# A change to a kernel

A Trainium2 kernel in raw Bass for eight cores. Each change is traced through the code before it is run; then its result is given, and at the end why.

## The inputs

From the reference program:

~~~python
kernel_name = 'mk_seq_preln_d1_jaxref_2048_50e964'
def setup_inputs(seed: int = 0):
    np.random.seed(seed)
    _w = jnp.asarray
    def _L0_attn_setup():
        import jax, jax.numpy as jnp
        import numpy as np
        EPS = 1e-06
        def rms_norm(x, weight):
            xf = x.astype(jnp.float32)
            normed = xf * jax.lax.rsqrt(jnp.mean(xf * xf, axis=-1, keepdims=True) + EPS)
            return normed.astype(x.dtype) * weight
        B, S, E = (2, 4096, 2048)
        H, D, M = (16, 128, 1024)
        key = jax.random.key(seed)
        ks = jax.random.split(key, 8)
        std = 0.02
        return {'query_input': jax.random.normal(ks[0], (B, S, E), dtype=jnp.float32), 'W_in': jax.random.normal(ks[1], (H * D, E), dtype=jnp.float32) * std, 'W_q': jax.random.normal(ks[2], (D, D), dtype=jnp.float32) * std, 'W_k': jax.random.normal(ks[3], (D, D), dtype=jnp.float32) * std, 'W_v': jax.random.normal(ks[4], (D, D), dtype=jnp.float32) * std, 'stored_patterns': jax.random.normal(ks[5], (H, M, D), dtype=jnp.float32) * std, 'norm_query_w': jnp.ones((E,), dtype=jnp.float32), 'norm_retrieved_w': jnp.ones((H * D,), dtype=jnp.float32), 'beta': jnp.asarray(1.0, dtype=jnp.float32)}
    _L0_attn_in = _L0_attn_setup()
    def _L0_ffn_setup():
        import jax, jax.numpy as jnp
        import numpy as np
        HIDDEN = 2048
        INTER = 8192
        B, S = (4, 1024)
        def _qmatmul(x, w_int8, scale):
            y = jnp.einsum('bsh,ho->bso', x, w_int8.astype(x.dtype))
            return y * scale
        key = jax.random.key(seed)
        ks = jax.random.split(key, 7)
        x = jax.random.normal(ks[0], (B, S, HIDDEN), dtype=jnp.float32)
        w_gate = jax.random.randint(ks[1], (HIDDEN, INTER), -128, 128, dtype=jnp.int32).astype(jnp.int8)
        w_up = jax.random.randint(ks[2], (HIDDEN, INTER), -128, 128, dtype=jnp.int32).astype(jnp.int8)
        w_down = jax.random.randint(ks[3], (INTER, HIDDEN), -128, 128, dtype=jnp.int32).astype(jnp.int8)
        s_gate = jax.random.uniform(ks[4], (INTER,), dtype=jnp.float32) * 0.02 + 0.001
        s_up = jax.random.uniform(ks[5], (INTER,), dtype=jnp.float32) * 0.02 + 0.001
        s_down = jax.random.uniform(ks[6], (HIDDEN,), dtype=jnp.float32) * 0.02 + 0.001
        return {'x': x, 'w_gate': w_gate, 'w_up': w_up, 'w_down': w_down, 's_gate': s_gate, 's_up': s_up, 's_down': s_down}
    _L0_ffn_in = _L0_ffn_setup()
    _d = {
        "L0_attn_query_input": _L0_attn_in["query_input"],
        "L0_attn_W_in": _L0_attn_in["W_in"],
        "L0_attn_W_q": _L0_attn_in["W_q"],
        "L0_attn_W_k": _L0_attn_in["W_k"],
        "L0_attn_W_v": _L0_attn_in["W_v"],
        "L0_attn_stored_patterns": _L0_attn_in["stored_patterns"],
        "L0_attn_norm_query_w": _L0_attn_in["norm_query_w"],
        "L0_attn_norm_retrieved_w": _L0_attn_in["norm_retrieved_w"],
        "L0_attn_beta": _L0_attn_in["beta"],
        "L0_ffn_w_gate": _L0_ffn_in["w_gate"],
        "L0_ffn_w_up": _L0_ffn_in["w_up"],
        "L0_ffn_w_down": _L0_ffn_in["w_down"],
        "L0_ffn_s_gate": _L0_ffn_in["s_gate"],
        "L0_ffn_s_up": _L0_ffn_in["s_up"],
        "L0_ffn_s_down": _L0_ffn_in["s_down"],
    }
    _x0 = _d["L0_attn_query_input"]
    _d["L0_attn_query_input"] = jax.random.normal(jax.random.fold_in(jax.random.key(seed), 1), (2, 4096, 2048), dtype=_x0.dtype)
    del _x0
    return _d
~~~

## The kernel

This version passes the check below. Parts that the changes do not touch are left out, as marked.

~~~python
import numpy as np
from contextlib import ExitStack
import concourse.bass as bass
import concourse.mybir as mybir
from concourse.bass_utils import run_bass_kernel_spmd
F32 = mybir.dt.float32
BF16 = mybir.dt.bfloat16
I8 = mybir.dt.int8
I32 = mybir.dt.int32
U8 = mybir.dt.uint8
AF = mybir.ActivationFunctionType
ALU = mybir.AluOpType
NCORE = 8
T = 1024
NT = 8
HT = 512
E = 2048
EC = 16
H = 16
D = 128
M = 1024
MC = 8
II = 8192
IC = 64
NQ = 4
EPS_LN = 1e-5
EPS_RMS = 1e-6
# ... lines 28 to 32 left out
O_A = 84480
O_NS = 117248
O_PAT = 125440
O_FUSE = 0
O_SG = 131072
O_NQT = 133632
O_X = 166400
O_T3 = 182784
O_WR = 184832
O_W = 193024
ARENA = 209408
N_HALF = 14
class Lane:
    def __init__(self, sem):
        self.sem = sem
# ... lines 48 to 50 left out
    def wait(self, *toks):
        for tok in toks:
            if tok is None:
                continue
            sem, val = tok
            if self.seen.get(id(sem), 0) >= val:
                continue
            self.seen[id(sem)] = val
            self.ops.append(lambda En, s=sem, v=val: En.wait_ge(s, v))
    def do(self, fn, *toks):
        self.wait(*toks)
        self.ops.append(fn)
    def tick(self, fn, *toks):
        self.wait(*toks)
        self.n += 1
        self.ops.append(lambda En, fn=fn, s=self.sem: fn(En).then_inc(s, 1))
        return (self.sem, self.n)
class Slot:
    def __init__(self, sem):
        self.sem = sem
        self.n = 0
    def dma(self, lane, dst, src, *toks):
        lane.wait(*toks)
        self.n += 16
        lane.ops.append(lambda En, d=dst, s=src, h=self.sem: En.dma_start(out=d, in_=s).then_inc(h, 16))
        return (self.sem, self.n)
def _build_nc():
    nc = bass.Bass("TRN2", target_bir_lowering=False)
    def din(name, shape, dt):
        return nc.dram_tensor(name, shape, dt, kind="ExternalInput").ap()
    x_d = din("x", [NT, 128, E], F32)
    win_d = din("winT", [H, 128, E], F32)
    mats_d = din("mats", [128, 512], F32)
    cols_d = din("cols", [128, 1 + EC + 2 * IC], F32)
    patT_d = din("patT", [H, 128, M], F32)
    wr_d = din("wr", [128, E], F32)
    sd_d = din("sd", [128, E], F32)
    wg_d = din("wg", [IC, 128, E], I8)
    wu_d = din("wu", [IC, 128, E], I8)
    wd_d = din("wd", [NQ, 16, 128, E], I8)
    out_d = nc.dram_tensor("out", [NT, 128, E], F32, kind="ExternalOutput").ap()
    x1sp_d = nc.dram_tensor("x1sp", [NT, 128, E], F32, kind="ExternalOutput").ap()
    ctx = ExitStack()
    with ctx:
        def sb(name, cols, dt):
            return ctx.enter_context(nc.sbuf_tensor(name, [128, cols], dt))
        AR = sb("arena", ARENA, U8)
        ARb = AR.bitcast(BF16)
        ARf = AR.bitcast(F32)
        mats = sb("mats_s", 512, BF16)
        wk, wq, wvT, ident = [mats[:, i * 128:(i + 1) * 128] for i in range(4)]
        gm = wk
        flag = sb("flag_s", 1, I32)
        cols = sb("cols_s", 1 + EC + 2 * IC, F32)
        beta = cols[:, 0:1]
        nqw = cols[:, 1:1 + EC]
        sgc = cols[:, 1 + EC:1 + EC + IC]
        suc = cols[:, 1 + EC + IC:1 + EC + 2 * IC]
        bsig = sb("bsig_s", 1, F32)
        warm = sb("warm_s", 2, F32)
        rs = sb("rs_s", NT * H, F32)
        bns = sb("bns_s", 2 * 24, F32)
        mv1 = sb("mv1_s", NT * 2, F32)
# ... lines 114 to 119 stand in the diff
        ssq = sb("ssq_s", 3 * NT, F32)
        rq = sb("rq_s", NT, F32)
        mv2 = sb("mv2_s", NT * 2, F32)
        r2 = sb("r2_s", NT, F32)
        n2 = sb("n2_s", NT, F32)
        nwa = sb("nwa_s", 8, F32)
        nwb = sb("nwb_s", 8, F32)
        npa = sb("npa_s", 8, F32)
        npb = sb("npb_s", 8, F32)
        def bv(off, n):
            return ARb[:, off // 2: off // 2 + n]
        def fv(off, n):
            return ARf[:, off // 4: off // 4 + n]
        PS = ctx.enter_context(nc.psum_tensor("PS", [128, 4096], F32))
        PSb = PS.bitcast(BF16)
        def sem(name):
            return ctx.enter_context(nc.semaphore(name))
        pe = Lane(sem("pe"))
        act = Lane(sem("act"))
        dve = Lane(sem("dve"))
        pool = Lane(sem("pool"))
# ... lines 141 to 158 stand in the diff
        def layer(safe):
            bank_free = [[] for _ in range(8)]
            xb = [fv(O_X, 2048), fv(O_X + 8192, 2048), fv(O_A + 16384, 2048), fv(O_A + 24576, 2048)]
# ... lines 162 to 168 stand in the diff
            pj = [bv(O_PJ + i * 1024, 512) for i in range(2)]
            A = bv(O_A, NT * E)
            A3 = A.rearrange("p (j c) -> p j c", c=E)
            nqT = [bv(O_NQT + hf * 16384, 8192).rearrange("p (ec t) -> p ec t", t=HT) for hf in range(2)]
            x1T = nqT
            t3 = fv(O_T3, 512)
            aw = [fv(O_T3, 256), fv(O_T3 + 1024, 256)]
            wr = fv(O_WR, 2048)
# ... lines 177 to 187 stand in the diff
            t_ones = dve.tick(lambda En: En.memset(v3[:, :, D:VW], 1.0))
            slots = [(0, h) for h in range(H)]
            slots += [(1, h) for h in [H - 1] + list(range(8, H - 1)) + list(range(8))]
            NS = len(slots)
            w_heads = []
            w_index = []
            for hf, h in slots:
                if not w_heads or w_heads[-1] != h:
                    w_heads.append(h)
                w_index.append(len(w_heads) - 1)
            e_heads = []
            for hf, h in slots:
                if h not in e_heads:
                    e_heads.append(h)
            t_w = {}
            w_done = {}
            t_pat = {}
            pat_done = {}
            def load_w(n):
                if n < len(w_heads) and n not in t_w:
# ... lines 208 to 214 stand in the diff
                t_wr[1] = s_sc.dma(sp, cols[:, 1 + EC:], cols_d[:, 1 + EC:])
            def newton(dst, src, n, tok, eng):
                def op(f, e=eng):
                    def run():
                        tok[0] = e.tick(f, tok[0])
                    return run
                ops = [op(lambda En: En.tensor_scalar(dst.bitcast(I32), src.bitcast(I32), -0.5, 1597463007.0,
                                                      ALU.mult, ALU.add), dve)]
                if eng is dve:
                    ya, yb = nwa[:, 0:n], nwb[:, 0:n]
                    for _ in range(3):
                        ops += [op(lambda En: En.tensor_tensor(ya, dst, dst, ALU.mult)),
                                op(lambda En: En.scalar_tensor_tensor(yb, ya, -0.5, src, ALU.mult, ALU.mult)),
                                op(lambda En: En.scalar_tensor_tensor(dst, yb, 1.5, dst, ALU.add, ALU.mult))]
                else:
                    ya, yb = npa[:, 0:n], npb[:, 0:n]
                    for _ in range(3):
                        ops += [op(lambda En: En.tensor_tensor(ya, dst, dst, ALU.mult)),
                                op(lambda En: En.tensor_tensor(yb, ya, src, ALU.mult)),
                                op(lambda En: En.tensor_scalar(ya, yb, -0.5, 1.5, ALU.mult, ALU.add)),
                                op(lambda En: En.tensor_tensor(dst, ya, dst, ALU.mult))]
# ... lines 236 to 239 left out
            def moments(xt, k, mv, i0, i1, *toks):
                st = bns[:, k * 24:(k + 1) * 24]
                dve.wait(*toks)
                for i in range(i0, i1):
                    t = dve.tick(lambda En, i=i: En.bn_stats(st[:, i * 6:(i + 1) * 6],
                                                             xt[:, i * 512:(i + 1) * 512]))
                if i1 == 4:
                    t = dve.tick(lambda En: En.bn_aggr(mv, st), t)
                return t
            t_c1 = [None] * NT
# ... lines 250 to 260 stand in the diff
            def ln_shift(j, t):
                return dve.tick(lambda En: En.tensor_scalar(c1[:, 4 * j:4 * j + 1], mv1[:, 2 * j:2 * j + 1],
                                                            r1[:, 2 * j + 1:2 * j + 2], -1.0, ALU.mult, ALU.mult), t)
            t_ic2 = [None, None]
            c13 = c1[:].rearrange("p (j c) -> p j c", c=4)
            mv13 = mv1[:].rearrange("p (j c) -> p j c", c=2)
            r13 = r1[:].rearrange("p (j c) -> p j c", c=2)
            def ln_more(j, n):
                i = slice(j, j + n)
                dve.do(lambda En: En.scalar_tensor_tensor(c13[:, i, 1], mv13[:, i, 0], -1.0, r13[:, i, 0],
                                                          ALU.mult, ALU.mult), (dve.sem, dve.n))
                t = dve.tick(lambda En: En.tensor_scalar(c13[:, i, 2], r13[:, i, 0], 1.0, None, ALU.add))
                t = dve.tick(lambda En: En.reciprocal(ic2[:, i], c13[:, i, 2]), t)
                t_ic2[j // 4] = dve.tick(lambda En: En.scalar_tensor_tensor(e2[:, i], ic2[:, i], EPS_LN, ic2[:, i],
                                                                            ALU.mult, ALU.mult), t)
            t_half = {}
            def ln_apply(j, t_nb, parts=1):
                r, c = r1[:, 2 * j:2 * j + 2], c1[:, 4 * j:4 * j + 4]
                w = E // parts
                for i in range(parts):
                    cs = slice(i * w, (i + 1) * w)
                    t_nqs[j] = pool.tick(lambda En, cs=cs: En.tensor_scalar(ns[j % 2][:, cs], xb[j % 4][:, cs], r[:, 1:2],
                                                                            c[:, 0:1], ALU.mult, ALU.add),
                                         t_nb, t_x[j], nsfree[j % 2])
                    t_half[(j, i * w)] = t_nqs[j]
            def transposed(b, src, k0, n, *toks):
                pb = PSb[:, b * 1024: b * 1024 + n * 128]
                pe.wait(*bank_free[b], *toks)
                for i in range(n):
                    f = lambda En, i=i: En.transpose(pb[:, i * 128:(i + 1) * 128],
                                                     src[:, (k0 + i) * 128:(k0 + i + 1) * 128], ident)
                    if i < n - 1:
                        pe.do(f)
# ... lines 294 to 296 left out
            def nqT_part(j, k0, n, b, eng=dve, between=None):
                pb, t = transposed(b, ns[j % 2], k0, n, t_half.get((j, k0 * 128), t_nqs[j]), t_mats)
                if k0 + n == EC:
                    nsfree[j % 2] = t
                hf, o = j // 4, (j % 4) * 128
                if eng is dve:
                    w3 = nqw[:, k0:k0 + n].unsqueeze(2).to_broadcast([128, n, 128])
                    t = dve.tick(lambda En: En.tensor_tensor(nqT[hf][:, k0:k0 + n, o:o + 128], pb, w3, ALU.mult),
                                 t, t_cols)
                else:
                    act.wait(t)
                    for i in range(n):
                        if between is not None and i == n // 2:
                            between()
                        t = act.tick(lambda En, i=i: En.activation(nqT[hf][:, k0 + i, o:o + 128], pb[:, i, :], AF.Identity,
                                                                   scale=nqw[:, k0 + i:k0 + i + 1]))
                bank_free[b] = [t]
# ... lines 314 to 365 stand in the diff
                act.do(lambda En: En.activation(warm[:, 1:2], warm[:, 0:1], AF.Exp), t_warm[0])
                proj_tiles(0, 2)
                nqT_part(3, 0, 8, 2)
                nqT_part(3, 8, 8, 3)
                proj_tiles(2, 3)
# ... lines 371 to 384 stand in the diff
                    ln_apply(j, ln_shift(j, tk[j][0]))
                for j in range(4, NT):
                    b = 2 + 3 * (j - 4)
                    at(b - 2, 0, lambda j=j: load_late(j))
                    at(b, 3, lambda j=j: stats(j, 0, 2))
                    at(b + 1, 0, lambda j=j: stats(j, 2, 4))
                    at(b + 1, 1, lambda j=j: root(j))
                    at(b + 2, 0, lambda j=j: apply(j))
                    at(b + 2, 2, lambda j=j: nqT_part(j, 0, 8, 6))
                    at(b + 3, 2, lambda j=j: nqT_part(j, 8, 8, 6))
                late = [jobs[k] for k in sorted(jobs)]
                late = [f for fs in late for f in fs]
                sums = []
                for j, s, p in ((0, 9, 0), (1, 9, 3), (2, 12, 0), (3, 12, 3)):
                    sums.append(lambda j=j: squares(j, 0, 0, 8, t_A[0]))
                    at(s, p, sums[-1])
                for j, s, p in ((0, 15, 0), (1, 15, 3), (2, 16, 0), (3, 16, 3)):
                    sums.append(lambda j=j: squares(j, 1, 8, 14, t_A[0]))
                    at(s, p, sums[-1])
                return jobs, late, sums
            t_kT = {}
            tg = [None]
# ... lines 407 to 413 stand in the diff
                                                     start=True, stop=True))
                    dst = kT[:, h * M + c * 512: h * M + (c + 1) * 512]
                    src = bank(b)
                else:
                    for i in range(4):
                        mc = (c - 2) * 4 + i
                        f = lambda En, i=i, mc=mc: En.matmul(bank(b, 128, i * 128), pat[:, mc * 128:(mc + 1) * 128],
                                                             wvT, start=True, stop=True)
                        if i < 3:
                            pe.do(f)
                        else:
                            t = pe.tick(f)
                    g = h * MC + (c - 2) * 4
                    dst = v3[:, g:g + 4, 0:D]
# ... lines 428 to 434 stand in the diff
                    t = dve.tick(lambda En: En.tensor_copy(dst, src), t)
                bank_free[b] = [t]
                (t_kT if c < 2 else t_v).setdefault(h, []).append(t)
            t_pj = {}
            def proj(s, k0, k1):
                hf, h = slots[s]
                n = w_index[s]
                if k0 == 0:
                    pe.wait(t_w[n], *bank_free[6])
                w = wb[n % 4]
                for ec in range(k0, k1):
                    if ec % 8 == 0:
                        pe.wait(*t_nqT[hf][ec])
                    f = lambda En, ec=ec: En.matmul(bank(6), w[:, ec * 128:(ec + 1) * 128], nqT[hf][:, ec, :],
                                                    start=(ec == 0), stop=(ec == EC - 1))
                    if ec < EC - 1:
                        pe.do(f)
                if k1 == EC:
                    projected(s, pe.tick(f))
            def projected(s, t):
# ... lines 455 to 458 left out
                t_pj[s] = dve.tick(lambda En: En.tensor_copy(pj[s % 2], bank(6)), t)
                bank_free[6] = [t_pj[s]]
            def proj_tiles(j0, j1):
                pe.wait(t_w[0])
                for ec in range(EC):
                    if ec % 8 == 0:
                        pe.wait(*t_nqT[0][ec][j0:j1])
                    f = lambda En, ec=ec: En.matmul(bank(6, (j1 - j0) * 128, j0 * 128), wb[0][:, ec * 128:(ec + 1) * 128],
                                                    nqT[0][:, ec, j0 * 128:j1 * 128], start=(ec == 0), stop=(ec == EC - 1))
                    if ec < EC - 1 or j1 < 4:
                        pe.do(f)
# ... lines 470 to 472 left out
            def scores(s, p):
                hf, h = slots[s]
                b = 2 * (p % 2)
                pe.wait(t_pj[s], t_kT[h][p // 2], *bank_free[b], *bank_free[b + 1])
                for i in range(2):
                    mc = 2 * p + i
                    f = lambda En, i=i, mc=mc: En.matmul(bank(b + i), kT[:, h * M + mc * 128: h * M + (mc + 1) * 128],
                                                         pj[s % 2], start=True, stop=True)
                    if i == 0:
                        pe.do(f)
                    else:
                        t = pe.tick(f)
                t = act.tick(lambda En: En.activation(eT[s % 2][:, p * 1024:(p + 1) * 1024], bank(b, 1024), AF.Exp), t)
                bank_free[b] = [t]
                bank_free[b + 1] = [t]
                t_exp[s] = t
            def scores_max(s, p):
# ... lines 490 to 492 left out
                pe.wait(t_pj[s], *t_kT[h], *bank_free[0], *bank_free[1])
# ... lines 494 to 497 left out
                t = dve.tick(lambda En: En.tensor_reduce(warm[:, 0:1], bank(0, 1024), mybir.AxisListType.X, ALU.max),
                             t, (act.sem, act.n))
                t = dve.tick(lambda En: En.tensor_scalar(warm[:, 1:2], warm[:, 0:1], -1.0, None, ALU.mult), t)
                t = act.tick(lambda En: En.activation(scratch, bank(0, 1024), AF.Exp, bias=warm[:, 1:2]),
                             t, (pe.sem, pe.n))
# ... lines 503 to 509 left out
            def values(s, j):
# ... lines 511 to 513 left out
                if j % 2 == 0:
                    pe.wait(*bank_free[b])
# ... lines 516 to 534 left out
            t_spill = [None] * NT
# ... lines 536 to 554 left out
            def rows_g(hf, banks, eng):
                j0 = hf * 4
                js = [j0 + i for i in range(4)]
# ... lines 558 to 564 left out
                def mean():
                    cs = (0, 1, 2) if hf == 0 else (0, 1)
# ... lines 567 to 580 left out
                def weighted(j, c):
                    cs = slice(c * 256, (c + 1) * 256)
                    tok[("w", c % 2)] = pool.tick(lambda En: En.tensor_tensor(aw[c % 2], A3[:, j, cs], wr[:, cs], ALU.mult),
                                                  t_A[hf], t_wr[0], tok.get(("s", c % 2)))
                def summed_w(j, c):
                    x = xg[j % 3]
                    cs = slice(c * 256, (c + 1) * 256)
                    tok[("s", c % 2)] = dve.tick(lambda En: En.scalar_tensor_tensor(
                        x[:, cs], aw[c % 2], rq[:, j:j + 1], x[:, cs], ALU.mult, ALU.add),
                        t_x[j], t_rq[0], tok[("w", c % 2)])
                    if c % 2 == 1:
                        ended(j, c // 2, tok[("s", 1)])
                def summed(j, c):
                    x = xg[j % 3]
                    cs = slice(c * 512, (c + 1) * 512)
                    t = dve.tick(lambda En: En.scalar_tensor_tensor(
                        t3, A3[:, j, cs], rq[:, j:j + 1], wr[:, cs], ALU.mult, ALU.mult), t_rq[0], t_wr[0], tok.get("t3"))
                    tok["t3"] = dve.tick(lambda En: En.tensor_tensor(x[:, cs], x[:, cs], t3, ALU.add), t_x[j], t)
                    ended(j, c, tok["t3"])
                def ended(j, c, t):
                    tok[(j, c)] = t
                    if c == 3:
                        t_spill[j] = s_spill[j].dma(sp, x1sp_d[j], xg[j % 3], t)
                def stats(j, c):
                    x, st, mv = xg[j % 3], bns[:, (j % 2) * 24:(j % 2) * 24 + 24], mv2[:, 2 * j:2 * j + 2]
                    u = u1[:, 2 * j:2 * j + 1]
                    t = dve.tick(lambda En: En.bn_stats(st[:, c * 6:(c + 1) * 6], x[:, c * 512:(c + 1) * 512]), tok[(j, c)])
                    if c == 3:
                        t = dve.tick(lambda En: En.bn_aggr(mv, st), t)
                        tok[j] = [dve.tick(lambda En: En.tensor_scalar(u, mv[:, 1:2], e2[:, j:j + 1], None, ALU.add), t)]
                def root(j, n):
                    u = u1[:, 2 * j:2 * j + 2 * n].rearrange("p (j c) -> p j c", c=2)[:, :, 0]
                    tok[j][0] = tok[j + n - 1][0]
                    run_all(newton(r2[:, j:j + n], u, n, tok[j], eng))
                    mv = mv2[:, 2 * j:2 * j + 2 * n].rearrange("p (j c) -> p j c", c=2)[:, :, 0]
                    def shift():
                        t = dve.tick(lambda En: En.scalar_tensor_tensor(n2[:, j:j + n], mv, -1.0, r2[:, j:j + n],
                                                                        ALU.mult, ALU.mult), tok[j][0])
                        for i in range(n):
                            tok[j + i] = [t]
                    return shift
                def x1n(j):
                    t_x1n[j] = act.tick(lambda En: En.activation(ns[j % 2], xg[j % 3], AF.Identity,
                                                                 bias=n2[:, j:j + 1], scale=r2[:, j:j + 1]),
                                        tok[j][0], nsfree[j % 2])
                    if j + 3 < NT:
                        load_x(j + 3, t_spill[j], t_x1n[j])
                def x1T_of(j, pos):
                    for k, k0 in enumerate((0, 8)):
# ... lines 630 to 636 stand in the diff
                        for c in range(4):
                            at(p0 + 2 * c + 2, lambda j=j, c=c: stats(j, c))
                        at(p0 + 9, lambda j=j: shifts.update({j: root(j, 1)}))
                        at(p0 + 11, lambda j=j: shifts[j]())
                        at(p1, lambda j=j: x1n(j))
                        x1T_of(j, (p1 + 2, p1 + 4))
                    for j, p0 in ((4, 35), (5, 36), (6, 47), (7, 48)):
                        at(p0, lambda j=j: squares(j, 1, 8, 16, t_A[1]))
                else:
                    for i, j in enumerate(js):
                        p0 = 6 + 6 * i
                        for c in range(4):
                            at(p0 + (0, 0, 2, 2)[c], lambda j=j, c=c: summed(j, c))
                            at(p0 + (3, 3, 4, 4)[c], lambda j=j, c=c: stats(j, c))
                        at(p0 + 5, lambda j=j: root(j, 1)())
                        at(p0 + 8, lambda j=j: x1n(j))
                        x1T_of(j, (p0 + 10, p0 + 12))
                return sorted(plan, key=lambda e: e[0])
            def slow_attention(late, sums):
                for s in range(NS):
# ... lines 657 to 661 left out
                    if hf == 0 and s > 0:
                        for c in range(4):
                            kv(e_heads.index(h), c, dve)
# ... lines 665 to 670 left out
                for j in range(3):
                    load_x(j, t_nqs[NT - 1], pat_done[H - 1])
# ... lines 673 to 676 left out
            def load_late(j):
                t_x[j] = s_x[j % 4].dma(sp, xb[j % 4], x_d[j], t_nqs[j - 4], t_w[max(t_w)])
            jobs, late, sums = second_rows()
# ... lines 680 to 682 left out
            else:
                side = []
                for s in range(NS):
                    hf, h = slots[s]
                    if s == H:
                        for j in range(3):
                            load_x(j, t_nqs[NT - 1], pat_done[H - 1])
# ... lines 690 to 708 left out
            fuse = bv(O_FUSE, IC * T).rearrange("p (ic t) -> p ic t", t=T)
# ... lines 710 to 717 left out
            def load_gu(i):
                if i >= NI:
                    return
                ic = items[i][0]
# ... lines 722 to 730 left out
            def item(i, late=None):
                ic, hfs = items[i]
# ... lines 733 to 740 left out
                for k, (b0, w) in enumerate(((bg, wg), (bu, wu))):
                    pe.wait(t_wg[i][k])
                    for n, hf in enumerate(hfs):
                        pe.wait(*bank_free[b0 + n], *t_x1T[hf])
# ... lines 745 to 752 left out
                    if k == 0:
                        t_g = t
# ... lines 755 to 762 left out
                t_s = act.tick(lambda En: En.activation(sg, bank(bg, 512 * nh), AF.Silu, scale=sgc[:, ic:ic + 1]),
                               t_g, t_wr[1], sg_free[z], pv_done[0])
                c0 = hfs[0] * 512
                t = dve.tick(lambda En: En.scalar_tensor_tensor(fuse[:, ic, c0:c0 + 512 * nh], bank(bu, 512 * nh),
                                                                suc[:, ic:ic + 1], sg, ALU.mult, ALU.mult), t_u, t_s, t_wr[1])
                sg_free[z] = t
                for n in range(nh):
                    bank_free[bg + n] = [t_s]
                    bank_free[bu + n] = [t]
                t_fuse[ic] = t
            pv_done = [None]
            def tail_values():
                for j in range(4):
                    values(NS - 1, j)
                pv_done[0] = (pe.sem, pe.n)
            okb = bv(O_ET + 8192, 128)
            cnt = bv(O_ET + 8448, 1)
            tf = [None]
            def check_rows():
                ok = fv(O_ET + 8704, 128)
                t = dve.tick(lambda En: En.tensor_scalar(ok, rs[:], 2.0 ** -60, None, ALU.is_ge), pv_done[0])
                tf[0] = dve.tick(lambda En: En.scalar_tensor_tensor(okb, rs[:], 2.0 ** 60, ok, ALU.is_le, ALU.mult), t)
            def check_heads():
                t = pe.tick(lambda En: En.matmul(bank(7, 1), okb, v3[:, 0, D:D + 1], start=True, stop=True),
                            tf[0], *bank_free[7])
                tf[0] = dve.tick(lambda En: En.tensor_copy(cnt, bank(7, 1)), t)
                bank_free[7] = [tf[0]]
            def check_all():
                t = pe.tick(lambda En: En.matmul(PS[0:1, 7 * 512:7 * 512 + 1], cnt, v3[:, 0, D:D + 1],
                                                 start=True, stop=True), tf[0], *bank_free[7])
                t_flag[0] = dve.tick(lambda En: En.tensor_scalar(flag[0:1, :], PS[0:1, 7 * 512:7 * 512 + 1],
                                                                 float(NT * H * 128), None, ALU.not_equal), t)
                bank_free[7] = [t_flag[0]]
            checks = {N_HALF + 1: check_rows, N_HALF + 2: check_heads, N_HALF + 3: check_all}
            for i in range(NI):
                if i == 0 and not safe:
                    item(0, tail_values)
                else:
                    if i == N_HALF:
                        assert not side
                        t_gend = (dve.sem, dve.n)
                        act.wait(t_gend, t_spill[5], t_x1n[5])
                    item(i)
                    while side and side[0][0] <= 3 * i:
                        side.pop(0)[1]()
                    if not safe and i in checks:
# ... lines 809 to 816 stand in the diff
            NG = NQ * 16
            t_wd = {}
            wd_done = {}
            def load_wd(g):
                if g < NG and g not in t_wd:
                    toks = [wd_done.get(g - 8)]
                    if g < 8:
                        toks += g_end if g < 3 else [h_end]
                    t_wd[g] = s_wd[g % 8].dma(pool, wdb[g % 8], wd_d[g // 16, g % 16], *toks)
            for g in range(8):
                load_wd(g)
            fb = [bg for bg in range(8)]
            jorder = fb[4:] + fb[:4] if (NI - 1) % 2 == 0 else fb[:4] + fb[4:]
            t_xr = {}
            ep = {}
            t_out = {}
            pairs = [(q, j) for q in range(NQ) for j in jorder]
# ... lines 834 to 867 stand in the diff
                    for j in jorder:
                        if g == 0:
                            pe.wait(*bank_free[j])
                        for c in range(4):
                            if j == jorder[-1] and c == 3:
                                wd_done[q * 16 + g] = pe.tick(down(q, g, j, c))
                            else:
                                pe.do(down(q, g, j, c))
# ... lines 876 to 895 stand in the diff
            e.wait(t_flag[0])
        fast = [e.ops for e in lanes]
        for e in lanes:
            e.ops = []
            e.wait(*ends)
        outs_slow = layer(True)
# ... lines 902 to 929 left out
def _prepare(L0_attn_query_input, L0_attn_W_in, L0_attn_W_q, L0_attn_W_k, L0_attn_W_v,
# ... lines 931 to 936 left out
    B, S, E_ = x.shape
    xt = x.reshape(B * S, E_)
    winT = np.ascontiguousarray(f32(L0_attn_W_in).reshape(H, 128, EC, 128).transpose(0, 3, 2, 1)).reshape(H, 128, E)
# ... lines 940 to 942 left out
    cols = np.ascontiguousarray(np.concatenate(
        [np.broadcast_to(f32(L0_attn_beta).reshape(1, 1), (128, 1)), f32(L0_attn_norm_query_w).reshape(EC, 128).T,
         f32(L0_ffn_s_gate).reshape(IC, 128).T, f32(L0_ffn_s_up).reshape(IC, 128).T], axis=1))
    wr = np.ascontiguousarray(np.broadcast_to(f32(L0_attn_norm_retrieved_w), (128, E)))
    sd = np.ascontiguousarray(np.broadcast_to(f32(L0_ffn_s_down), (128, E)))
# ... lines 948 to 957 left out
        in_maps.append(dict(shared, x=xs))
    return in_maps, (B, S, E_)
def kernel(**inputs):
    in_maps, (B, S, E_) = _prepare(**inputs)
# ... lines 962 to 965 left out
~~~

## The check

Each version is built for the chip and then run in the instruction-level simulator with its race detector on. The run must end, and the outputs must be finite and agree with the reference within bounds. A version can fail by a data race, a semaphore race, a deadlock, NaN or inf, wrong values, a read of memory that it has not written, or a refusal by the build. The simulator fills memory that was never written with NaN and refuses most reads of bytes that still belong to an earlier tile.

## Change 1, to the kernel above

~~~diff
--- before.py
+++ after.py
@@ -114,6 +114,7 @@
         u1 = sb("u1_s", NT * 2, F32)
         r1 = sb("r1_s", NT * 2, F32)
         c1 = sb("c1_s", NT * 4, F32)
+        epc = sb("epc_s", 2, F32)
         ic2 = sb("ic2_s", NT, F32)
         e2 = sb("e2_s", NT, F32)
         ssm = sb("ssm_s", NT, F32)
@@ -141,18 +142,17 @@
         sp = Lane(sem("sp"))
         s_cols = Slot(sem("dcols"))
         s_mats = Slot(sem("dmats"))
-        s_xh = Slot(sem("dxh"))
         s_sc = Slot(sem("dsc"))
         s_x = [Slot(sem("dx%d" % i)) for i in range(4)]
         s_w = [Slot(sem("dw%d" % i)) for i in range(4)]
-        s_pat = [Slot(sem("dp%d" % i)) for i in range(2)]
+        s_pat = [Slot(sem("dp%d" % i)) for i in range(4)]
         s_wr = Slot(sem("dwr"))
         s_spill = [Slot(sem("dsp%d" % i)) for i in range(NT)]
         s_wd = [Slot(sem("dwd%d" % i)) for i in range(8)]
         s_sd = Slot(sem("dsd"))
         s_xg = [Slot(sem("dxg%d" % i)) for i in range(3)]
-        s_xr = [Slot(sem("dxr%d" % i)) for i in range(4)]
-        s_out = [Slot(sem("dout%d" % i)) for i in range(4)]
+        s_xr = [Slot(sem("dxr%d" % i)) for i in range(8)]
+        s_out = [Slot(sem("dout%d" % i)) for i in range(9)]
         def bank(b, n=512, at=0):
             return PS[:, b * 512 + at: b * 512 + at + n]
         t_flag = [None]
@@ -162,7 +162,7 @@
             xg = [fv(O_X, 2048), fv(O_X + 8192, 2048), fv(O_PAT, 2048)]
             ns = [bv(O_NS, 2048), bv(O_NS + 4096, 2048)]
             wb = [bv(O_W + i * 4096, 2048) for i in range(4)]
-            patb = [bv(O_PAT + i * 2048, 1024) for i in range(2)]
+            patb = [bv(O_PAT + i * 2048, 1024) for i in range(4)]
             kT = bv(O_KT, 16384)
             v3 = bv(O_V, H * MC * VW).rearrange("p (g c) -> p g c", c=VW)
             eT = [bv(O_ET + i * 8192, 4096) for i in range(2)]
@@ -177,11 +177,11 @@
             t_x = [None] * NT
             t_cols = s_cols.dma(act, cols[:, 0:1 + EC], cols_d[:, 0:1 + EC])
             t_mats = s_mats.dma(pool, mats[:], mats_d)
-            t_xh = s_xh.dma(sp, xb[0][:, 0:1024], x_d[0][:, 0:1024])
-            t_x[0] = s_x[0].dma(sp, xb[0][:, 1024:E], x_d[0][:, 1024:E])
-            for j in range(1, 4):
+            for j in range(4):
                 t_x[j] = s_x[j].dma(sp, xb[j], x_d[j])
             t_warm = [dve.tick(lambda En: En.memset(warm[:], 1.0))]
+            dve.do(lambda En: En.memset(epc[:, 0:1], EPS_LN))
+            t_epc = dve.tick(lambda En: En.memset(epc[:, 1:2], EPS_RMS * EPS_LN))
             t_warm[0] = act.tick(lambda En: En.activation(warm[:, 1:2], warm[:, 0:1], AF.Sigmoid), t_warm[0])
             t_bsig = act.tick(lambda En: En.activation(bsig[:], beta, AF.Sigmoid), t_cols)
             t_warm[0] = act.tick(lambda En: En.sqrt(warm[:, 1:2], warm[:, 0:1]), t_warm[0])
@@ -208,7 +208,7 @@
                     t_w[n] = s_w[n % 4].dma(pool, wb[n % 4], win_d[w_heads[n]], w_done.get(n - 4))
             def load_pat(n):
                 if n < H and n not in t_pat:
-                    t_pat[n] = s_pat[n % 2].dma(pool, patb[n % 2], patT_d[e_heads[n]], pat_done.get(n - 2))
+                    t_pat[n] = s_pat[n % 4].dma(pool, patb[n % 4], patT_d[e_heads[n]], pat_done.get(n - 4))
             t_wr = [None, None]
             def load_wr():
                 t_wr[0] = s_wr.dma(sp, wr, wr_d, t_w[max(t_w)])
@@ -250,11 +250,10 @@
             t_nqs = [None] * NT
             nsfree = [None, None]
             t_nqT = [{0: [], 8: []}, {0: [], 8: []}]
-            def ln_in(j, i0=0, i1=4, loaded=None):
+            def ln_in(j, i0=0, i1=4):
+                return moments(xb[j % 4], j % 2, mv1[:, 2 * j:2 * j + 2], i0, i1, t_x[j])
+            def radicands(j, t):
                 u, mv = u1[:, 2 * j:2 * j + 2], mv1[:, 2 * j:2 * j + 2]
-                t = moments(xb[j % 4], j % 2, mv, i0, i1, loaded or t_x[j])
-                if i1 < 4:
-                    return None
                 dve.do(lambda En: En.tensor_scalar(u[:, 0:1], mv[:, 1:2], EPS_LN, None, ALU.add), t)
                 return dve.tick(lambda En: En.tensor_scalar(u[:, 1:2], mv[:, 1:2], 1.0 + EPS_RMS,
                                                             EPS_RMS * EPS_LN, ALU.mult, ALU.add), t)
@@ -314,52 +313,58 @@
                 t_nqT[hf][k0].append(t)
             def first_rows():
                 t_s = [None] * 4
+                def root(j):
+                    t_s[j] = act.tick(lambda En: En.activation(r1[:, 2 * j + 1:2 * j + 2], mv1[:, 2 * j + 1:2 * j + 2],
+                                                               AF.Sqrt, bias=epc[:, 1:2], scale=1.0 + EPS_RMS),
+                                      t_s[j], t_epc)
                 def inverse(j):
-                    u = u1[:, 2 * j:2 * j + 2]
-                    t_s[j] = dve.tick(lambda En: En.reciprocal(u, u), (dve.sem, dve.n))
-                def root(j):
-                    t_s[j] = act.tick(lambda En: En.sqrt(r1[:, 2 * j:2 * j + 2], u1[:, 2 * j:2 * j + 2]), t_s[j])
+                    r = r1[:, 2 * j + 1:2 * j + 2]
+                    t_s[j] = dve.tick(lambda En: En.reciprocal(r, r), t_s[j])
+                def roots(n):
+                    return act.tick(lambda En: En.activation(r13[:, 0:n, 0], mv13[:, 0:n, 1], AF.Sqrt, bias=epc[:, 0:1]),
+                                    (dve.sem, dve.n))
                 def apply(j):
                     ln_apply(j, ln_shift(j, t_s[j]), 2)
                 def turn(n):
                     pe.wait(t_mats)
                     for _ in range(n):
                         pe.do(lambda En: En.matmul(bank(6, 384), ident, mats[:, 128:512], start=True, stop=True))
-                ln_in(0, 0, 2, t_xh)
-                ln_in(0, 2, 4)
+                def last_roots():
+                    root(3)
+                    t_r0[0] = roots(4)
+                t_s[0] = ln_in(0)
+                root(0)
                 inverse(0)
-                root(0)
                 apply(0)
                 pool.wait(t_x[2])
                 load_pat(0)
                 load_w(0)
-                nqT_part(0, 0, 8, 0, act)
+                t_s[1] = ln_in(1)
+                nqT_part(0, 0, 8, 0, act, lambda: root(1))
+                nqT_part(0, 8, 8, 1, act)
                 t_g = pe.tick(lambda En: En.matmul(bank(7, 128), wk, wq, start=True, stop=True), t_mats)
-                ln_in(1)
+                tg[0] = act.tick(lambda En: En.activation(gm, bank(7, 128), AF.Identity, scale=bsig[:, 0:1]),
+                                 t_g, t_bsig)
+                bank_free[7] = [tg[0]]
+                ln_in(2, 0, 1)
                 inverse(1)
-                root(1)
-                nqT_part(0, 8, 8, 1, act)
-                ln_in(2, 0, 1)
                 apply(1)
-                ln_in(2, 1, 4)
+                t_s[2] = ln_in(2, 1, 4)
+                nqT_part(1, 0, 8, 2, act, lambda: root(2))
+                ln_in(3, 0, 1)
                 inverse(2)
-                nqT_part(1, 0, 8, 2, act, lambda: root(2))
-                nqT_part(1, 8, 8, 3, act)
-                turn(6)
-                ln_in(3, 0, 1)
                 apply(2)
                 load_pat(1)
                 load_w(1)
-                ln_in(3, 1, 4)
+                t_s[3] = ln_in(3, 1, 4)
+                nqT_part(1, 8, 8, 3, act, last_roots)
+                turn(6)
                 inverse(3)
-                root(3)
                 apply(3)
+                load_pat(2)
                 load_w(2)
-                nqT_part(2, 0, 8, 0, act)
-                tg[0] = dve.tick(lambda En: En.tensor_scalar(gm, bank(7, 128), bsig[:, 0:1], None, ALU.mult),
-                                 t_g, t_bsig)
-                bank_free[7] = [tg[0]]
-                nqT_part(2, 8, 8, 1)
+                nqT_part(2, 0, 8, 0)
+                nqT_part(2, 8, 8, 1, act)
                 turn(2)
                 kv(0, 0, act, 4)
                 kv(0, 1, act, 5)
@@ -371,14 +376,21 @@
                 proj_tiles(3, 4)
                 kv(0, 2, dve, 7)
                 kv(0, 3, act, 4)
+                load_pat(3)
                 load_w(3)
+            t_r0 = [None]
+            def first_more():
+                t = dve.tick(lambda En: En.reciprocal(r13[:, 0:4, 0], r13[:, 0:4, 0]), t_r0[0])
+                ln_more(0, 4)
             def second_rows():
-                jobs = {(1, 0): [lambda: ln_more(0, 4)], (14, 0): [lambda: ln_more(4, 4)], (11, 0): [load_wr]}
+                jobs = {(1, 0): [first_more], (14, 0): [lambda: ln_more(4, 4)], (11, 0): [load_wr]}
                 def at(s, p, f):
                     jobs.setdefault((s, p), []).append(f)
                 tk = {}
                 def stats(j, i0, i1):
-                    tk[j] = [ln_in(j, i0, i1)]
+                    t = ln_in(j, i0, i1)
+                    if i1 == 4:
+                        tk[j] = [radicands(j, t)]
                 def root(j):
                     run_all(newton(r1[:, 2 * j:2 * j + 2], u1[:, 2 * j:2 * j + 2], 2, tk[j], pool))
                 def apply(j):
@@ -407,7 +419,7 @@
             t_v = {}
             def kv(n, c, eng, b=7):
                 h = e_heads[n]
-                pat = patb[n % 2]
+                pat = patb[n % 4]
                 pe.wait(t_pat[n], tg[0], *bank_free[b])
                 if c < 2:
                     t = pe.tick(lambda En: En.matmul(bank(b), gm, pat[:, c * 512:(c + 1) * 512],
@@ -428,7 +440,7 @@
                     src = bank(b).rearrange("p (g d) -> p g d", d=D)
                 if c == 3:
                     pat_done[n] = t
-                    load_pat(n + 2)
+                    load_pat(n + 4)
                 if eng is act:
                     t = act.tick(lambda En: En.activation(dst, src, AF.Copy), t)
                 else:
@@ -630,7 +642,7 @@
                         at(pos[k], lambda k0=k0: x1T_part(hf, j, k0, banks[(k0 // 8) % len(banks)]))
                 shifts = {}
                 if hf == 0:
-                    for j, p0, p1 in zip(js, (6, 17, 28, 39), (19, 28, 40, 51)):
+                    for j, p0, p1 in zip(js, (6, 17, 28, 39), (20, 28, 40, 51)):
                         for c in range(8):
                             at(p0 - 1 + c, lambda j=j, c=c: weighted(j, c))
                             at(p0 + c, lambda j=j, c=c: summed_w(j, c))
@@ -809,8 +821,8 @@
                         checks[i]()
             sdt = fv(O_WR, 2048)
             wdb = [bv(O_X + i * 4096, 2048) for i in range(3)] + [bv(O_NQT + i * 4096, 2048) for i in range(5)]
-            xr = [fv(O_NQT + 20480 + i * 2048, 512) for i in range(4)]
-            ob = [fv(O_X + 12288, 512), fv(O_X + 14336, 512), fv(O_NQT + 28672, 512), fv(O_NQT + 30720, 512)]
+            xr = [fv(O_W + i * 2048, 512) for i in range(8)]
+            ob = [fv(O_X + 12288, 512), fv(O_X + 14336, 512)] + [fv(O_NQT + 20480 + i * 2048, 512) for i in range(6)]
             h_end = up_done[NI - 1]
             g_end = t_x1n[5:] + t_spill[5:]
             t_sd = s_sd.dma(sp, sdt, sd_d, t_gend)
@@ -834,34 +846,37 @@
             def load_xr(k):
                 if k < len(pairs):
                     q, j = pairs[k]
-                    t_xr[k] = s_xr[k % 4].dma(act, xr[k % 4], x1sp_d[j][:, q * 512:(q + 1) * 512],
-                                              t_spill[j], ep.get(k - 4), h_end)
-            for k in range(4):
+                    t_xr[k] = s_xr[k % 8].dma(act, xr[k % 8], x1sp_d[j][:, q * 512:(q + 1) * 512],
+                                              t_spill[j], ep.get(k - 8), h_end)
+            for k in range(8):
                 load_xr(k)
             t_res = {}
             def residual(k):
                 if k < len(pairs) and k not in t_res:
                     j = pairs[k][1]
-                    t_res[k] = act.tick(lambda En: En.activation(xr[k % 4], xr[k % 4], AF.Identity,
+                    t_res[k] = act.tick(lambda En: En.activation(xr[k % 8], xr[k % 8], AF.Identity,
                                                                  bias=c1[:, 4 * j + 1:4 * j + 2],
                                                                  scale=c1[:, 4 * j + 2:4 * j + 3]), t_xr[k])
                 return t_res.get(k)
-            def epilogue(k, t):
+            def epilogue(k, t, a=0, b=512, out=None):
                 q, j = pairs[k]
-                o = ob[k % 4]
-                t = dve.tick(lambda En: En.tensor_tensor(o, bank(j), sdt[:, q * 512:(q + 1) * 512], ALU.mult),
-                             t, t_sd, t_out.get(k - 4), h_end, *g_end)
+                o = ob[k % 8][:, a:b]
+                cs = slice(q * 512 + a, q * 512 + b)
+                t = dve.tick(lambda En: En.tensor_tensor(o, bank(j, b - a, a), sdt[:, cs], ALU.mult),
+                             t, t_sd, t_out.get(k - 8), h_end, *g_end)
                 bank_free[j] = [t]
-                t = dve.tick(lambda En: En.tensor_tensor(o, o, xr[k % 4], ALU.add), t, residual(k))
+                t = dve.tick(lambda En: En.tensor_tensor(o, o, xr[k % 8][:, a:b], ALU.add), t, residual(k))
                 ep[k] = t
-                t_out[k] = s_out[k % 4].dma(sp, out_d[j][:, q * 512:(q + 1) * 512], o, t)
+                t = (out or s_out[k % 8]).dma(sp, out_d[j][:, cs], o, t)
                 residual(k + 1)
-                load_xr(k + 4)
-            def down(q, g, j, c):
+                load_xr(k + 8)
+                return t
+            ends_out = []
+            def down(q, g, j, c, a=0, b=512):
                 ic = g * 4 + c
-                return lambda En: En.matmul(bank(j), fuse[:, ic, j * 128:(j + 1) * 128],
-                                            wdb[(q * 16 + g) % 8][:, c * 512:(c + 1) * 512],
-                                            start=(ic == 0), stop=(ic == IC - 1))
+                return lambda En: En.matmul(bank(j, b - a, a), fuse[:, ic, j * 128:(j + 1) * 128],
+                                            wdb[(q * 16 + g) % 8][:, c * 512 + a:c * 512 + b],
+                                            start=(ic == 0), stop=(ic == IC - 1 and b == 512))
             for q in range(NQ):
                 for g in range(14):
                     pe.wait(t_wd[q * 16 + g], *[t_fuse[g * 4 + c] for c in range(4)])
@@ -876,20 +891,23 @@
                     load_wd(q * 16 + g + 8)
                 pe.wait(t_wd[q * 16 + 14], t_wd[q * 16 + 15], *t_fuse[56:])
                 for k, j in enumerate(jorder):
-                    for g in (14, 15):
-                        for c in range(4):
-                            if g == 15 and c == 3:
-                                t = pe.tick(down(q, g, j, c))
-                            else:
-                                pe.do(down(q, g, j, c))
-                    epilogue(q * 8 + k, t)
+                    halves = ((0, 256, s_out[7]), (256, 512, s_out[8])) if q * 8 + k == 31 else ((0, 512, None),)
+                    for a, b, out in halves:
+                        for g in (14, 15):
+                            for c in range(4):
+                                if g == 15 and c == 3:
+                                    t = pe.tick(down(q, g, j, c, a, b))
+                                else:
+                                    pe.do(down(q, g, j, c, a, b))
+                        t_out[q * 8 + k] = epilogue(q * 8 + k, t, a, b, out)
+                        ends_out.append(t_out[q * 8 + k])
                 wd_done[q * 16 + 14] = t
                 wd_done[q * 16 + 15] = t
                 load_wd(q * 16 + 22)
                 load_wd(q * 16 + 23)
-            return [t_out[k] for k in range(len(pairs) - 4, len(pairs))]
+            return ends_out[-9:]
         outs_fast = layer(False)
-        slots_all = [s_cols, s_sc, s_mats, s_wr, s_sd, s_xh] + s_x + s_w + s_pat + s_spill + s_wd + s_xg + s_xr + s_out
+        slots_all = [s_cols, s_sc, s_mats, s_wr, s_sd] + s_x + s_w + s_pat + s_spill + s_wd + s_xg + s_xr + s_out
         ends = [(e.sem, e.n) for e in (pe, act, dve, pool, sp) if e.n] + [(e.sem, e.n) for e in slots_all]
         lanes = (pe, act, dve, pool, sp)
         for e in lanes:
~~~

### Trace

1. The hunks in order.
 - `epc`, two fp32 columns, is new.
 - Slots: `s_xh` goes, `s_pat` grows to 4, `s_xr` to 8, `s_out` to 9.
 - `patb` grows to four buffers of 2048 bytes.
 - Row 0 of x loads in one DMA, and two memsets fill `epc`.
 - `load_pat` goes to modulo 4.
 - `ln_in` loses its radicands, which become `radicands`.
 - `first_rows` takes the root on ACT and the reciprocal on DVE, is reordered, and evacuates bank 7 on ACT.
 - `first_more` finishes r1 column 0. `kv` uses `n % 4` and `load_pat(n + 4)`.
 - A side-job position moves from 19 to 20.
 - `xr` moves to O_W, and `ob` has eight buffers.
 - The last output tile (k=31) is split into column halves 0:256 and 256:512, on `s_out[7]` and `s_out[8]`.
 - `ends_out[-9:]` replaces the last four outputs.

2. Space. The named tensors sum to 209408 (arena) + 1024 (mats) + 4 + 580 (cols) + 4 + 8 + 512 (rs) + 192 (bns) + 192 (mv1, u1, r1) + 128 (c1) + 96 (ic2, e2, ssm) + 96 (ssq) + 32 (rq) + 64 (mv2) + 64 (r2, n2) + 128 (Newton scratch) = 212532. `epc` makes it 212540. Rounding each tensor up to 32 bytes gives 212672. The Trainium skill puts the usable size at about 208 KiB, which is 212992, so it fits. The semaphores counted come to 58, below the 256 on the core, of which some are reserved.

3. Do four pattern buffers hit a neighbour? They cover 125440 to 133632, and O_NQT begins at 133632. `xg[2]` covers the same 8192 bytes. Its load waits on `pat_done[H - 1]`, and matmuls complete in order, so all pattern reads are over. O_SG at 131072 lies inside, but the printed wait at N_HALF includes `t_spill[5], t_x1n[5]`, the last users of `xg[2]`. The scratch of `squares` and `scores_max` is in omitted lines and stays open.

4. Pattern semaphores. Loads 0, 1 and 2 fill slots 0, 1 and 2. `kv(0, 3, act, 4)` sets `pat_done[0]` and queues load 4 on slot 0, then `load_pat(3)` fills slot 3. Load 4 waits for `pat_done[0]`, whose matmuls waited on `t_pat[0]`, so slot 0 goes 16 then 32 with no shared count. The last, n=15, uses slot 3 after `pat_done[11]`. `kv` reads `patb[n % 4]`, matching the load.

5. Are the early statistics right and ordered? The old r1 column 1 was sqrt(1/(var(1+EPS_RMS)+EPS_RMS*EPS_LN)). The new one is the reciprocal of the root with `scale=1.0 + EPS_RMS` and bias `epc[:, 1:2]`, which is the same. `root(j)` waits `t_s[j], t_epc`, `inverse(j)` waits the ACT tick, and `ln_shift` waits `inverse`. `roots(4)` is called after `t_s[3] = ln_in(3, 1, 4)`, so `(dve.sem, dve.n)` covers all four variances and the first `epc` memset. It writes r1 columns 0, 2, 4 and 6, while POOL may read column 5: the bytes are disjoint. `first_more` waits `t_r0[0]`, and `ln_more` then waits `(dve.sem, dve.n)`, which includes the reciprocal.

6. A cycle between ACT, DVE and POOL? ACT runs `nqT_part(0, 0, ...)`, which needs `apply(0)`, with `root(1)` in its middle, which needs `ln_in(1)`. DVE then does `inverse(1)` and `apply(1)`. `root(2)` sits in `nqT_part(1, 0, ...)`, which needs `apply(1)`, issued earlier on DVE and POOL. `last_roots` needs `ln_in(3)`, which precedes `inverse(3)` on DVE. `apply(2)` waits `nsfree[0]` from part (0, 8), `apply(3)` waits `nsfree[1]` from part (1, 8), and both parts are issued earlier. No cycle.

7. Bank 7 and `gm`. `gm` is `wk`. The ACT write waits `t_g`, when PE has read `wk`, and `t_bsig`. `kv` waits `tg[0]`. `turn` reads `mats[:, 128:512]` and `ident` only. This closes.

8. Second rows: `stats(j, 0, 2)` leaves `tk` unset, `stats(j, 2, 4)` sets it from `radicands`, and `root(j)` runs in the next part. `x1n(0)` at 20 still follows the shift at 17 and precedes its transposes at 22. Closed.

9. Down phase buffers. `xr` fills O_W to O_W+16384, the end of the arena. Loads wait `h_end`, the last up matmul, and PE order covers earlier weight reads. Whether a SiLU buffer lies there is in omitted lines. `ob[2..7]` covers O_NQT+20480 to +32768, past the five `wdb` buffers ending at +20480. For k=9, `ob[1]` waits `t_out.get(1)`. `load_xr(k + 8)` waits `ep[k]`. For k=31, `xr[7]` is last filled by k=31's own load after `ep[23]`.

10. End tokens: 33 appended, and the last nine are k=24 to 30 plus both halves of 31. `s_out[7]` and `s_out[8]` carry one half each, so no count mixes.

11. The split at q=3, k=7. Take j as `jorder[-1]`. The first half writes `bank(j, 256, 0)` for g 14 and 15, eight matmuls, and ends with `t = pe.tick(...)`. `epilogue(31, t, 0, 256, s_out[7])` puts on DVE a `tensor_tensor` that reads `bank(j, b - a, a)`, columns 0:256, waiting on that tick. Does PE wait before the second half? The inner loop is only `pe.do(down(q, g, j, c, a, b))`. `bank_free[j] = [t]` is set by the epilogue, but `pe.wait(*bank_free[j])` stands only under `if g == 0` in the earlier loop. So PE goes straight on to write columns 256:512 of the same bank j, on all 128 partitions.

12. Is that overlap real? The bytes are disjoint, and accumulation itself is sound: bits set by the earlier 512-column matmuls persist, and only ic=0 starts the group. Reading before the stop is allowed when synchronised. But one bank is 512 fp32, so both halves lie in one 2 KiB bank. The Trainium skill's PSUM page states that a TensorE write and a VectorE read on one bank and quadrant at once raise `PSUM_COLLISION`, disjoint columns included. It asks for a guard by bank, not by address. DVE starts when the first half's last matmul completes, and PE then has eight 256-column matmuls ready, so the two streams meet. Elsewhere each printed evacuation is followed by a `bank_free` wait before PE returns to that bank.

13. Weighing. The early statistics, slots and end tokens close on printed lines. What stays is the unordered pair in bank j at k=31: DVE reads columns 0:256 while PE writes columns 256:512. If the detector judges by bank, this fails in the first layer's last tile. If it judged only by bytes, the version would pass. The forecast is a PSUM bank conflict.

Verdict before the run: it fails with a data race (chance of passing: 36 in 100).

### Result

The version failed with a data race.

~~~text
PsumBankConflict: PSUM bank conflict (core 0): DVE READ(PS) and the earlier PE WRITE(PS) both use PSUM bank 7, partitions 0-31, and nothing orders them: the earlier instruction is PE instruction #8403 and engine DVE is only synchronized with PE instructions through #8395.
Prior Instruction I-9157 :  PE Matmult out=[dt.float32@PS_set+3840:[[4096, 128], [1, 256]]] in=[dt.bfloat16@arena_set+76800:[[104704, 128], [1, 256]], dt.bfloat16@arena_set+65408:[[104704, 128], [1, 128]]] start_tensor_calc=False stop_tensor_calc=True tile_size=(128, 128) tile_position=(0, 0)  update:S[pe]++1
Current Instruction I-22537 : DVE TensorTensor out=[dt.float32@arena_set+41088:[[52352, 128], [1, 256]]] in=[dt.float32@PS_set+3584:[[4096, 128], [1, 256]], dt.float32@arena_set+47744:[[52352, 128], [1, 256]]] op=AluOpType.mult  update:S[dve]++1
~~~

## Trying a fix

Step 11 found it: DVE reads `PS_set+3584`, bank 7, synchronized through PE #8395, the first half's last matmul. #8403, eight later, writes `PS_set+3840`, same bank. The second half needs PE to wait on `bank_free[j]`, which the first epilogue sets after its PSUM read.

~~~diff
--- before.py
+++ after.py
@@ -894,4 +894,5 @@
                     halves = ((0, 256, s_out[7]), (256, 512, s_out[8])) if q * 8 + k == 31 else ((0, 512, None),)
                     for a, b, out in halves:
+                        pe.wait(*bank_free[j])
                         for g in (14, 15):
                             for c in range(4):
~~~

PE now starts columns 256:512 only after DVE has read columns 0:256, while the first half's output DMA can still run beside the second half. DVE's read depends only on earlier work, so no cycle forms; for every other tile the wait is already covered by the one under `if g == 0`. What remains is a hidden second fault, such as a check on reading the first half, whose matmuls never set stop, or omitted lines around the buffers. Chance of passing: 88 in 100.

The patched version stopped with an error in the simulator.

~~~text
RuntimeError: Attempt to read from psum tensor PS but that data is in the middle of an accumulation group. 
~~~

### A second try, on top of the first

The bank conflict is gone, and a second fault now shows: the first patch ordered the read, but inside an open group. The message names only `PS`, no bank. In change 1, `stop=(ic == IC - 1 and b == 512)` is false for all eight first-half matmuls of k=31, since b is 256, and every earlier matmul has ic below 63. `epilogue(31, t, 0, 256, s_out[7])` therefore reads columns 0:256 before any stop; only the second half's last matmul carries one, over columns 256:512. A repair must close the whole group before either read. Stopping the first half alone would leave the second half accumulating in a bank whose group has just been stopped. Unsplit matmuls, followed by the two column epilogues, avoid that and the PE wait too.

~~~diff
--- before.py
+++ after.py
@@ -893,12 +893,11 @@
                 for k, j in enumerate(jorder):
                     halves = ((0, 256, s_out[7]), (256, 512, s_out[8])) if q * 8 + k == 31 else ((0, 512, None),)
+                    for g in (14, 15):
+                        for c in range(4):
+                            if g == 15 and c == 3:
+                                t = pe.tick(down(q, g, j, c))
+                            else:
+                                pe.do(down(q, g, j, c))
                     for a, b, out in halves:
-                        pe.wait(*bank_free[j])
-                        for g in (14, 15):
-                            for c in range(4):
-                                if g == 15 and c == 3:
-                                    t = pe.tick(down(q, g, j, c, a, b))
-                                else:
-                                    pe.do(down(q, g, j, c, a, b))
                         t_out[q * 8 + k] = epilogue(q * 8 + k, t, a, b, out)
                         ends_out.append(t_out[q * 8 + k])
~~~

The last matmul, 512 columns wide with stop set, now precedes both reads, and both epilogues wait on its tick, so neither the open group nor the bank conflict can recur. The output of k=31 still leaves in halves on `s_out[7]` and `s_out[8]`, and the end tokens still number nine. The overlap of PE work with the first half's output is given up. The remaining risk is a fault later in the run, in the final waits or the second layer. Chance of passing: 92 in 100.

The patched version passed the check.

The run confirms that one 512-column group, stopped before both half reads, passes; it was not run on a chip. The patch cures both faults and gives up the overlap of the second half's matmuls with the first half's epilogue. "A repair must close the whole group before either read" is unproven: no run tried a stop on the first half alone. In `down`, `a`, `b` and `and b == 512` now have no effect.

## Why change 1 failed

The PSUM page of the Trainium skill guards a read against TensorE writes by bank and quadrant, so disjoint columns do not help. A chip would be harmed when the two overlap: the skill states a `PSUM_COLLISION` error and mostly wrong data for the reader.

The second rule is the simulator's: in this kernel it refuses a read of PSUM data whose accumulation group has no stop yet, even when a semaphore orders the read. The skill allows a synchronised read of a partial sum on the hardware, so this refusal alone does not show harm on a chip.

Before the change, each tile's matmuls ended with a 512-column one that carried the stop, and its tick came before the one read of the bank.

The trace in hindsight. The forecast was right. Step 11 decided it by finding no PE wait between the halves, and step 12 supplied the rule by bank. The space total of 212672 bytes, the 58 semaphores and the 33 end tokens hold. The first result settles the doubt in step 13: the detector judges by bank and partitions.

Step 12 also held that reading before the stop is allowed when synchronised. That is so on the hardware, but the run of the first try shows that the simulator refuses it. Steps 3 and 9 left the scratch and SiLU buffers open on omitted lines; the patched version changes neither `patb` nor `xr` and passed, so the check found no fault there.

To carry over. When an evacuation is split by columns so that its first part starts early, check whether TensorE still writes other columns of the same PSUM bank in the same 32-partition quadrants. A tick on the first part's last matmul does not order the later ones. For the simulator, also check that the columns read early have had their stop: a wait orders the read but does not close the accumulation group. The hardware allows a synchronised read of a partial sum.
